# A change to a kernel

A Trainium2 kernel in raw Bass. Each change is traced through the code before it is run; then its result is given, and at the end why.

## The inputs

From the reference program:

~~~python
kernel_name = 'mk_adj_ffn_d1_adj_r2_495cfe'
_drawn_inputs = setup_inputs
def setup_inputs(seed: int=0):
    np.random.seed(seed)
    _w = jnp.asarray
    def _rec_inputs():
        import jax
        import jax.numpy as jnp
        _gk = jax.random.key(seed)
        x = 4.136e-05 + 0.9999 * jax.random.normal(jax.random.fold_in(_gk, 1), (2048, 256), jnp.float32)
        _a = jax.random.bernoulli(jax.random.fold_in(_gk, 2), 0.00195312, (2048, 2048))
        _a = jnp.logical_or(_a, jnp.swapaxes(_a, -1, -2))
        _af = _a.astype(jnp.float32)
        adj = _af
        return (x, adj)
    x, adj = _rec_inputs()
    def _L0_gnn_setup():
        import jax, jax.numpy as jnp
        import numpy as np
        N = 8192
        D_IN = 256
        D_OUT = 256
        AVG_DEG = 32.0
        key = jax.random.key(seed)
        k1, k2, k3, k4 = jax.random.split(key, 4)
        p = AVG_DEG / N
        adjacency = (jax.random.uniform(k1, (N, N)) < p).astype(jnp.float32)
        adjacency = jnp.maximum(adjacency, adjacency.T)
        node_degree = jnp.sum(adjacency, axis=1, keepdims=True) + 1.0
        x = jax.random.normal(k2, (N, D_IN), dtype=jnp.float32)
        W = jax.random.normal(k3, (D_IN, D_OUT), dtype=jnp.float32) * (1.0 / np.sqrt(D_IN))
        b = jax.random.normal(k4, (D_OUT,), dtype=jnp.float32) * 0.01
        return {'x': x, 'adjacency': adjacency, 'node_degree': node_degree, 'W': W, 'b': b}
    _L0_gnn_all = _L0_gnn_setup()
    _L0_gnn_in = {k: v for k, v in _L0_gnn_all.items() if k in ('W', 'b')}
    del _L0_gnn_all
    def _L0_ffn_setup():
        import jax, jax.numpy as jnp
        import numpy as np
        E = 8
        K = 1
        D = 256
        I = 1024
        B, T = (2, 1024)
        key = jax.random.key(seed)
        ks = jax.random.split(key, 7)
        s = 0.02
        x = jax.random.normal(ks[0], (B, T, D), jnp.float32)
        gate_w = jax.random.normal(ks[1], (E, D), jnp.float32) * s
        w1 = jax.random.normal(ks[2], (E, I, D), jnp.float32) * s
        w2 = jax.random.normal(ks[3], (E, D, I), jnp.float32) * s
        w3 = jax.random.normal(ks[4], (E, I, D), jnp.float32) * s
        sw1 = jax.random.normal(ks[5], (I, D), jnp.float32) * s
        sw2 = jax.random.normal(ks[6], (D, I), jnp.float32) * s
        return {'x': x, 'gate_w': gate_w, 'w1': w1, 'w2': w2, 'w3': w3, 'sw1': sw1, 'sw2': sw2}
    _L0_ffn_all = _L0_ffn_setup()
    _L0_ffn_in = {k: v for k, v in _L0_ffn_all.items() if k in ('gate_w', 'w1', 'w2', 'w3', 'sw1', 'sw2')}
    del _L0_ffn_all
    return {'x': x, 'adj': adj, 'L0_gnn_W': _L0_gnn_in['W'], 'L0_gnn_b': _L0_gnn_in['b'], 'L0_ffn_gate_w': _L0_ffn_in['gate_w'], 'L0_ffn_w1': _L0_ffn_in['w1'], 'L0_ffn_w2': _L0_ffn_in['w2'], 'L0_ffn_w3': _L0_ffn_in['w3'], 'L0_ffn_sw1': _L0_ffn_in['sw1'], 'L0_ffn_sw2': _L0_ffn_in['sw2']}
def setup_inputs(seed=0):
    import zlib
    import numpy as np
    out = dict(_drawn_inputs(seed))
    spreads = {}
    factors = {'L0_gnn_b': 8.0}
    for name, (base, spread) in spreads.items():
        noise = np.random.default_rng([zlib.crc32(name.encode()), seed]).standard_normal(out[name].shape)
        drawn = base * np.exp(spread * noise) if base else spread * noise
        out[name] = jnp.asarray(drawn.astype(out[name].dtype))
    for name, factor in factors.items():
        out[name] = (out[name] * factor).astype(out[name].dtype)
    return out
~~~

## The kernel

This version passes the check below. Parts that the changes do not touch are left out, as marked.

~~~python
from contextlib import ExitStack
import concourse.bass as bass
from concourse import mybir
F32 = mybir.dt.float32
F32R = mybir.dt.float32r
BF16 = mybir.dt.bfloat16
I32 = mybir.dt.int32
U32 = mybir.dt.uint32
ALU = mybir.AluOpType
ACT = mybir.ActivationFunctionType
AX_X = mybir.AxisListType.X
P = 128
BANK = 512
EPS = 1e-5
def gnn_moe(nc, x_in, adj_t, w_in, b_in, gate_t, experts, sw1_t, sw2_t, out):
    N, D = x_in.shape
    E = gate_t.shape[1]
    I = sw1_t.shape[1]
    NT = N // P
    KD = D // P
    NI = I // P
    QT = BANK // P
    NQ = NT // QT
    CJ = 2
    NC = NT // CJ
    RAW = 4
    TURN = NT - 4
    AR = 4
    HALF = 2 * P
    NB = 2 * NQ * NI
    STEPS = NT + E - 1
    WCOL = experts.shape[2]
    W2AT = 2 * KD * I
    EC = 12
    ECW = WCOL // EC
    ER = 4
    EP = [0, W2AT // 4, W2AT, WCOL]
# ... lines 38 to 40 left out
    sorted_x = nc.dram_tensor("sorted_x", (STEPS * P, D), F32, kind="Internal").ap()
    sorted_y = nc.dram_tensor("sorted_y", (STEPS * P, D), F32, kind="Internal").ap()
    base = (nc.sbuf_base + 31) // 32 * 32
# ... lines 44 to 55 left out
    resid = place("resid", [P, NT, D], F32)
    norm = place("norm", [P, NT, D], F32)
# ... lines 58 to 65 left out
    ident = place("ident", [P, P], F32)
    ident_r = place("ident_r", [P, P], F32R)
    ones = place("ones", [P, P], BF16)
    before = place("before", [P, P], BF16)
# ... lines 70 to 76 left out
    stats = place("stats", [P, QT, 6], F32)
# ... lines 78 to 80 left out
    deg = place("deg", [P, QT], F32)
    dinv2 = place("dinv2", [P, QT], F32)
# ... lines 83 to 117 left out
    eraw = place("eraw", [P, ER, ECW], F32)
    zeros = place("zeros", [P, D], F32, zero_at)
    front = [top[0]]
    ering = place("ering", [P, 2, 2, WCOL], F32R)
# ... lines 122 to 127 left out
    w_raw = place("w_raw", [P, KD, D], F32, front)
    w_hi = place("w_hi", [P, KD, D], F32R, front)
# ... lines 130 to 134 left out
    agg = place("agg", [P, QT, D], F32, agg_at)
    count = place("count", [P, 2, CJ, BANK], BF16, front)
    assert front[0] <= top[0], (front[0], top[0])
    with ExitStack() as ctx:
        bank = [ctx.enter_context(nc.psum_tensor(f"bank{i}", [P, BANK], F32)) for i in range(8)]
        def sem(name):
            return ctx.enter_context(nc.semaphore(name))
        x_loaded = [sem(f"x_loaded{g}") for g in range(NQ)]
        bias_loaded = sem("bias_loaded")
        w_loaded = sem("w_loaded")
        shared_loaded = sem("shared_loaded")
        gate_loaded = sem("gate_loaded")
        adj_loaded = [sem(f"adj_loaded{r}") for r in range(RAW)]
        pad_zeroed = sem("pad_zeroed")
        consts = sem("consts")
        pool_self = sem("pool_self")
        dve_consts = sem("dve_consts")
        split_hi = sem("split_hi")
# ... lines 153 to 165 left out
        bias_added = sem("bias_added")
        adj_hi_ok = sem("adj_hi_ok")
        adj_lo_ok = sem("adj_lo_ok")
        adj_counted = sem("adj_counted")
        agg_tile = sem("agg_tile")
# ... lines 171 to 177 stand in the diff
        xfT_lo_ok = sem("xfT_lo_ok")
        logit_ps = sem("logit_ps")
        logit_ok = sem("logit_ok")
        sh_ps = sem("sh_ps")
        sh_gelu = sem("sh_gelu")
# ... lines 183 to 185 left out
        sh_free = sem("sh_free")
# ... lines 187 to 193 left out
        ehi_loaded = [sem(f"ehi_loaded{h}") for h in range(3)]
        eraw_loaded = [sem(f"eraw_loaded{s}") for s in range(ER)]
        elo_ok = sem("elo_ok")
# ... lines 197 to 213 left out
        def acc(it):
            return bank[it]
# ... lines 216 to 219 left out
        def _(sp):
# ... lines 221 to 224 left out
            def chunk(q, c, n):
                if n is not None:
                    sp.wait_ge(adj_lo_ok, (n - RAW + 1) * CJ)
                    sp.wait_ge(adj_counted, (n - RAW + 1) * CJ)
                src = adj_t[c * CJ * P:(c + 1) * CJ * P, bass.ds(q * BANK, BANK)]
                sp.dma_start(araw[:, c % RAW, :, :], src.rearrange("(j p) i -> p j i", p=P)
                             ).then_inc(adj_loaded[c % RAW], 16)
            for c in range(NC):
                chunk(0, c, c if c >= RAW else None)
            with sp.Fori(1, NQ) as q:
                for c in range(NC):
                    chunk(q, c, q * NC + c)
            sp.wait_ge(pad_zeroed, 16)
            for e in range(E):
                for c in range(EC):
                    n = e * EC + c
                    if n >= ER:
                        sp.wait_ge(elo_ok, n - ER + 1)
                    sp.dma_start(eraw[:, c % ER, :], experts[e, :, c * ECW:(c + 1) * ECW]
                                 ).then_inc(eraw_loaded[c % ER], 16)
            for q in range(NQ):
                sp.wait_ge(out_ok, QT * (q + 1))
                sp.dma_start(out[q * QT * P:(q + 1) * QT * P, :].rearrange("(t p) d -> p t d", p=P),
                             resid[:, q * QT:(q + 1) * QT, :]).then_inc(out_stored, 16)
            sp.wait_ge(out_stored, 16 * NQ)
        @block.gpsimd
        def _(pool):
            selfs = [0]
            def then_wait(ins):
                selfs[0] += 1
                ins.then_inc(pool_self, 1)
                pool.wait_ge(pool_self, selfs[0])
            then_wait(pool.memset(ident[:], 0.0))
            pool.affine_select(out=ident[:], in_=ident[:], compare_op=ALU.not_equal, fill=1.0, base=0,
                               pattern=[[-1, P]], channel_multiplier=1).then_inc(consts, 1)
            pool.memset(zeros[:], 0.0).then_inc(consts, 1)
            then_wait(pool.memset(ones[:], 1.0))
            pool.affine_select(out=before[:], in_=ones[:], compare_op=ALU.is_gt, fill=0.0, base=0,
                               pattern=[[1, P]], channel_multiplier=-1).then_inc(consts, 1)
            then_wait(pool.memset(upto[:], 1.0))
            pool.affine_select(out=upto[:], in_=upto[:], compare_op=ALU.is_ge, fill=0.0, base=0,
                               pattern=[[1, E], [-1, E]], channel_multiplier=0).then_inc(consts, 1)
            pool.iota(e_less[:], pattern=[[0, NT], [1, E]], base=-E, channel_multiplier=0,
                      allow_small_or_imprecise_dtypes=True).then_inc(consts, 1)
            pool.iota(k128[:], pattern=[[0, E], [P, NT]], base=0, channel_multiplier=0,
# ... lines 270 to 279 stand in the diff
                                   a_hi[:, u % AR, :].bitcast(F32), ALU.subtract).then_inc(adj_lo_ok, 1)
            def first_lows():
                pool.wait_ge(bias_loaded, 16)
                for t in range(NT):
                    adj_low(t % (RAW * CJ), t)
                    pool.wait_ge(z_copied, t + 1)
                    pool.tensor_tensor(norm[:, t, :], norm[:, t, :], bias[:], ALU.add).then_inc(bias_added, 1)
            def shared_lows(first, n):
                with pool.Fori(0, n // 2) as m:
                    for u in range(2):
# ... lines 290 to 331 stand in the diff
                    expert(pair * 2 + u, u, last)
            for s in range(2):
                pool.wait_ge(y_stored[s], 16 * ((STEPS + 1 - s) // 2))
            for t in range(NT):
                pool.indirect_dma_start(out=norm[:, t, :], out_offset=None, in_=sorted_y,
                                        in_offset=bass.IndirectOffsetOnAxis(ap=pos[:, t:t + 1], axis=0)
                                        ).then_inc(gathered[t // QT], 16)
        @block.scalar
        def _(act):
            act.dma_start(bias[:], b_in.rearrange("(a d) -> a d", a=1).partition_broadcast(P)
                          ).then_inc(bias_loaded, 16)
            act.dma_start(w_raw[:], w_in.rearrange("(k p) n -> p k n", p=P)).then_inc(w_loaded, 16)
# ... lines 344 to 356 stand in the diff
            def xn_high(t):
                act.wait_ge(xnT_ps, t + 1)
                if t >= 2:
                    act.wait_ge(z_ps, t - 1)
                act.activation(xnT_hi[:, t % 2], bank[4 + t % 2][:, 0:D].rearrange("p (k n) -> p k n", k=KD),
                               ACT.Copy).then_inc(xnT_hi_ok, 1)
            def z_high(t):
                act.wait_ge(z_ps, t + 1)
                act.activation(zz[:, t, 0, :], bank[6 + t % 2][:, 0:D], ACT.Copy).then_inc(z_hi_ok, 1)
                act.activation(norm[:, t, :], bank[6 + t % 2][:, 0:D], ACT.Copy).then_inc(z_copied, 1)
            def adj_high(u, loads, used):
                act.wait_ge(adj_loaded[u // CJ], loads * 16)
# ... lines 369 to 381 stand in the diff
            def adj_highs(q, first, last):
# ... lines 383 to 394 stand in the diff
                    act.activation(two_tiles(xfT_hi, q, b),
                                   bank[4 + b][:, :].rearrange("p (t k n) -> p t k n", t=2, k=KD),
                                   ACT.Copy).then_inc(xfT_hi_ok, 1)
            def shared_blocks(first, n):
                def one(u, m, early):
                    act.wait_ge(sh_ps, m + 1)
                    if not early:
                        act.wait_ge(sh_lo, m - 1)
                    act.activation(gel[:, u, :], bank[4 + u][:, 0:HALF], ACT.Gelu).then_inc(sh_gelu, 1)
                    act.wait_ge(sh_gelu, m + 1)
                    if not early:
                        act.wait_ge(sh_used, m - 1)
                    act.activation(gel_hi[:, u, :], gel[:, u, :], ACT.Copy).then_inc(sh_hi, 1)
                skip = 2 if first == 0 else 0
                for m in range(skip):
                    one(m, m, True)
                with act.Fori(0, (n - skip) // 2) as m:
                    for u in range(2):
# ... lines 413 to 432 stand in the diff
            act.wait_ge(top1_ok, 1)
            act.activation(wt_e[:], wt_d[:], ACT.Exp).then_inc(exp_ok, 1)
            def load_rows(s, u, dep):
                if dep is not None:
                    act.wait_ge(xsT_ps, dep)
                act.dma_start(xs[:, u, :], sorted_x[bass.ds(s * P, P), :]).then_inc(xs_loaded[u], 16)
            def rows_high(n):
                act.wait_ge(xsT_ps, n)
                act.activation(xsT_hi[:], bank[7][:, 0:D].rearrange("p (k n) -> p k n", k=KD), ACT.Copy
# ... lines 442 to 446 left out
            def y_copy(s, u, reuse):
# ... lines 448 to 450 left out
                act.activation(ysb[:, u, :], bank[6][:, 0:D], ACT.Copy).then_inc(y_copied, 1)
            def hid_highs(s):
                for h in range(IH):
                    act.wait_ge(hidT_ps, s * IH + (h + 1))
                    act.activation(hidT_hi[:, h * 4:(h + 1) * 4, :],
                                   bank[4 + h][:, :].rearrange("p (k n) -> p k n", n=P), ACT.Copy
                                   ).then_inc(hidT_hi_ok, 1)
            def y_store(s, u):
                act.wait_ge(y_ok, s + 1)
                act.dma_start(sorted_y[bass.ds(s * P, P), :], ysb[:, u, :]).then_inc(y_stored[u], 16)
            def step(s, u, i):
                if not isinstance(s, int) or s + 2 < STEPS:
                    load_rows(s + 2, 1 - u, s + 1)
                silus(s)
                if not isinstance(s, int) or s + 1 < STEPS:
                    rows_high(s + 2)
                y_copy(s - 1, u, None if isinstance(i, int) and i == 0 else i)
# ... lines 468 to 479 left out
            with act.Fori(1, (STEPS - 3) // 2) as i:
                for u in range(2):
                    step(i * 2 + (1 + u), u, i)
            for u in range(2):
                step(STEPS - 2 + u, u, (STEPS - 3) // 2)
            y_copy(STEPS - 1, 0, (STEPS - 1) // 2)
            y_store(STEPS - 1, 0)
        @block.vector
        def _(dve):
            selfs = [0]
            def chained(ins):
                selfs[0] += 1
                ins.then_inc(dve_self, 1)
            def settle():
                dve.wait_ge(dve_self, selfs[0])
# ... lines 495 to 506 stand in the diff
                settle()
                for i, t in enumerate(tiles_of):
                    dve.tensor_scalar(norm[:, t, :], resid[:, t, :], mv[:, i, 0:1], rstd[:, i:i + 1],
                                      ALU.subtract, ALU.mult).then_inc(ln_ready, 1)
            def group(q):
                return range(q * QT, (q + 1) * QT)
            def xn_low(t):
                dve.wait_ge(xnT_hi_ok, t + 1)
                dve.tensor_tensor(xnT_lo[:, t % 2], bank[4 + t % 2][:, 0:D].rearrange("p (k n) -> p k n", k=KD),
                                  xnT_hi[:, t % 2].bitcast(F32), ALU.subtract).then_inc(xnT_lo_ok, 1)
            def z_low(t):
                dve.wait_ge(z_hi_ok, t + 1)
                dve.wait_ge(z_copied, t + 1)
                dve.tensor_tensor(zz[:, t, 1, :], bank[6 + t % 2][:, 0:D], zz[:, t, 0, :].bitcast(F32),
                                  ALU.subtract).then_inc(z_ok, 1)
            def count_chunk(q, r, loads, n, first):
                dve.wait_ge(adj_loaded[r], loads * 16)
                into = count[:, q % 2, :, :]
                if first:
                    dve.tensor_scalar(into, araw[:, r, :, :], 0.0, None, ALU.not_equal).then_inc(adj_counted, CJ)
                else:
                    dve.wait_ge(adj_counted, n * CJ)
# ... lines 529 to 535 stand in the diff
            dve.tensor_tensor(w_lo[:], w_raw[:], w_hi[:].bitcast(F32), ALU.subtract).then_inc(split_lo, 1)
            xn_low(0)
# ... lines 538 to 551 stand in the diff
            def split_shared():
                dve.wait_ge(split_hi, 3)
                dve.tensor_tensor(gate_r[:, :, E:2 * E], gate_raw[:], gate_r[:, :, 0:E].bitcast(F32),
                                  ALU.subtract).then_inc(split_lo, 1)
                dve.wait_ge(split_hi, 5)
                dve.tensor_tensor(sw1_lo[:], sw1_raw[:], sw1_hi[:].bitcast(F32), ALU.subtract
                                  ).then_inc(split_lo, 1)
                dve.tensor_tensor(sw2_r[:, :, 1, :], sw2_raw[:], sw2_r[:, :, 0, :].bitcast(F32),
                                  ALU.subtract).then_inc(split_lo, 1)
            def count_chunks(q, first, last):
                for c in range(first, last):
                    n = q * NC + c
# ... lines 564 to 582 stand in the diff
                                                     ALU.max, ALU.add))
                settle()
            def xfT_lows(q):
                for b in range(2):
                    dve.wait_ge(xfT_hi_ok, 2 * q + b + 1)
                    dve.tensor_tensor(two_tiles(xfT_lo, q, b),
                                      bank[4 + b][:, :].rearrange("p (t k n) -> p t k n", t=2, k=KD),
                                      two_tiles(xfT_hi, q, b).bitcast(F32),
                                      ALU.subtract).then_inc(xfT_lo_ok, 1)
            def logits(q):
# ... lines 593 to 595 left out
                for b in range(2):
                    chained(dve.tensor_copy(logit[:, q * QT + 2 * b:q * QT + 2 * b + 2, :], part(b, 1)))
                settle()
                for b in range(2):
                    at = logit[:, q * QT + 2 * b:q * QT + 2 * b + 2, :]
                    dve.tensor_tensor(at, part(b, 0), at, ALU.add).then_inc(logit_ok, 1)
            def add_shared(hq):
                dve.wait_ge(sh_used, (hq + 1) * NI)
                for k in range(2):
                    chained(dve.tensor_tensor(resid[:, hq * 2 + k, :], bank[6 + k][:, 0:D],
                                              resid[:, hq * 2 + k, :], ALU.add))
                settle()
# ... lines 608 to 633 stand in the diff
            dve.wait_ge(logit_ok, 2 * NQ)
            dve.wait_ge(consts, 7)
            def step(ins):
                chained(ins)
                settle()
            def over_e(ap):
                return ap.rearrange("p (t a) -> p t a", a=1).to_broadcast([P, NT, E])
            step(dve.tensor_reduce(top1[:], logit[:], AX_X, ALU.max))
            step(dve.tensor_tensor(hot[:], logit[:], over_e(top1[:]), ALU.is_equal))
            step(dve.tensor_tensor(r_a[:], hot[:], e_less[:], ALU.mult))
# ... lines 644 to 646 left out
            dve.tensor_tensor(wt_d[:], top1[:], top1[:], ALU.subtract).then_inc(top1_ok, 1)
# ... lines 648 to 650 left out
            step(dve.tensor_tensor(rank[:], bank[1][:, 0:NT * E].rearrange("p (t e) -> p t e", e=E),
                                   scan[:, 0, ZT:, :], ALU.subtract))
            a = 0
            for sh in (1, 2, 4, 8):
                step(dve.tensor_tensor(scan[:, 1 - a, ZT:, :], scan[:, a, ZT:, :],
                                       scan[:, a, ZT - sh:ZT - sh + NT, :], ALU.add))
                a = 1 - a
            total = scan[:, a, ZT + NT - 1, :]
            step(dve.tensor_tensor(r_e[:], total.rearrange("p (e a) -> p e a", a=1).to_broadcast([P, E, NT]),
                                   k128[:], ALU.is_gt))
            step(dve.tensor_reduce(tiles[:], r_e[:], AX_X, ALU.add))
            step(dve.tensor_tensor(r_e[:, :, 0:E],
                                   tiles[:].rearrange("p (a e) -> p a e", a=1).to_broadcast([P, E, E]),
                                   upto[:], ALU.mult))
            step(dve.tensor_reduce(ends[:], r_e[:, :, 0:E], AX_X, ALU.add))
            step(dve.tensor_tensor(ebase[:], ends[:], tiles[:], ALU.subtract))
            step(dve.tensor_tensor(r_a[:], scan[:, a, ZT:, :], rank[:], ALU.add))
            step(dve.tensor_scalar(ebase[:], ebase[:], float(P), None, ALU.mult))
            step(dve.tensor_tensor(r_a[:], r_a[:],
                                   ebase[:].rearrange("p (a e) -> p a e", a=1).to_broadcast([P, NT, E]), ALU.add))
            step(dve.tensor_tensor(r_a[:], r_a[:], hot[:], ALU.mult))
            step(dve.tensor_reduce(pos_f[:], r_a[:], AX_X, ALU.add))
            dve.tensor_copy(pos[:], pos_f[:]).then_inc(routed, 1)
            step(dve.tensor_tensor(r_s[:], ends[:].rearrange("p (a e) -> p a e", a=1).to_broadcast([P, STEPS, E]),
                                   s_iota[:], ALU.is_le))
            step(dve.tensor_reduce(step_f[:], r_s[:], AX_X, ALU.add))
            step(dve.tensor_scalar(step_i[:], step_f[:], float(E - 1), None, ALU.min))
            step(dve.tensor_scalar(step_slot[:], step_i[:], 1, None, ALU.bitwise_and))
            step(dve.tensor_scalar(step_f[:], step_f[:], float(E - 1), float(EC), ALU.min, ALU.mult))
            step(dve.tensor_scalar(step_chunks[:], step_f[:], float(EUP), None, ALU.add))
            dve.tensor_scalar(end_i[:], ends[:], 1.0, None, ALU.add).then_inc(routed, 1)
            add_shared(2 * NQ - 3)
            for m in range(NB - 2 * NI, NB):
                if m == NB - NI + 2:
                    add_shared(2 * NQ - 2)
# ... lines 686 to 691 stand in the diff
            dve.tensor_tensor(wt[:], wt_e[:], wt_r[:], ALU.mult).then_inc(wt_ok, 1)
            def rows_low(n):
                dve.wait_ge(xsT_hi_ok, n)
                dve.tensor_tensor(xsT_lo[:], bank[7][:, 0:D].rearrange("p (k n) -> p k n", k=KD),
                                  xsT_hi[:].bitcast(F32), ALU.subtract).then_inc(xsT_lo_ok, 1)
            def hids(s):
                for h in range(IH):
                    dve.wait_ge(silu_ok, s * IH + (h + 1))
                    dve.tensor_tensor(hid[:, h * BANK:(h + 1) * BANK], bank[2 + h][:, :],
                                      sil[:, h * BANK:(h + 1) * BANK], ALU.mult).then_inc(hid_ok, 1)
            def hid_lows(s):
                for h in range(IH):
                    dve.wait_ge(hidT_hi_ok, s * IH + (h + 1))
                    dve.tensor_tensor(hidT_lo[:, h * 4:(h + 1) * 4, :],
                                      bank[4 + h][:, :].rearrange("p (k n) -> p k n", n=P),
                                      hidT_hi[:, h * 4:(h + 1) * 4, :].bitcast(F32), ALU.subtract
                                      ).then_inc(hidT_lo_ok, 1)
            def y_add(s, u):
                dve.wait_ge(y_copied, s + 1)
                dve.tensor_tensor(ysb[:, u, :], bank[6][:, D:2 * D], ysb[:, u, :], ALU.add).then_inc(y_ok, 1)
# ... lines 712 to 721 left out
            with dve.Fori(0, (STEPS - 3) // 2) as i:
                for u in range(2):
                    one_step(i * 2 + (1 + u), u, True)
            for u in range(2):
                one_step(STEPS - 2 + u, u, u == 0)
            y_add(STEPS - 1, (STEPS - 1) % 2)
            dve.wait_ge(wt_ok, 1)
            for q in range(NQ):
                dve.wait_ge(gathered[q], 16 * QT)
                for t in group(q):
                    dve.scalar_tensor_tensor(resid[:, t, :], norm[:, t, :], wt[:, t:t + 1], resid[:, t, :],
                                             ALU.mult, ALU.add).then_inc(out_ok, 1)
        @block.tensor
        def _(pe):
            shared_blocks_before = {q: 2 * q * NI if q < NQ - 1 else (2 * NQ - 3) * NI for q in range(NQ)}
            shared_halves_before = {q: 2 * q if q < NQ - 1 else 2 * NQ - 3 for q in range(NQ)}
            def transposes(into, source):
                for k in range(KD):
                    ins = pe.transpose(into[:, k * P:(k + 1) * P], source[:, k * P:(k + 1) * P], ident[:])
                return ins
            def xn_transpose(t):
# ... lines 743 to 745 left out
                transposes(bank[4 + t % 2], norm[:, t, :]).then_inc(xnT_ps, 1)
            def z_tile(t):
# ... lines 748 to 752 left out
                for k in range(KD):
                    for a, w in ((xnT_hi, w_hi), (xnT_lo, w_hi), (xnT_hi, w_lo)):
                        ins = pe.matmul(bank[6 + t % 2][:, 0:D], a[:, t % 2, k, :], w[:, k, :],
                                        start=n == 0, stop=n == 3 * KD - 1)
                        n += 1
                ins.then_inc(z_ps, 1)
            def agg_part(j, s, n, first=False):
# ... lines 760 to 765 stand in the diff
                                    start=False, stop=False)
                ins.then_inc(agg_tile, 1)
            def agg_end(q):
                for it in range(QT):
                    ins = pe.matmul(acc(it)[:, :], ident_r[:], zz[:, q * QT + it, :, :].rearrange("p h d -> p (h d)"),
# ... lines 771 to 781 stand in the diff
            pe.wait_ge(split_lo, 1)
            xn_transpose(0)
            for t in range(NT):
                if t + 1 < NT:
                    xn_transpose(t + 1)
                z_tile(t)
                if t >= 2:
                    pe.wait_ge(z_ok, t - 1)
                    agg_part(t - 2, (t - 2) % AR, t - 2, t == 2)
            for t in range(NT - 2, NT):
                pe.wait_ge(z_ok, t + 1)
                agg_part(t, t % AR, t)
# ... lines 794 to 800 stand in the diff
                    for u in range(AR):
                        agg_part(c * AR + u, u, c * AR + (q * NT + u))
# ... lines 803 to 808 stand in the diff
                    pe.wait_ge(sh_gelu, shared_blocks_before[q])
                for it in range(QT):
                    t = q * QT + it
                    pe.wait_ge(ln_ready, NT + t + 1)
                    ins = transposes(bank[4 + it // 2][:, (it % 2) * D:(it % 2 + 1) * D], norm[:, t, :])
                    if it % 2:
                        ins.then_inc(xfT_ps, 1)
# ... lines 816 to 823 stand in the diff
                    for k in range(KD):
                        for a in (xfT_hi, xfT_lo):
                            ins = pe.matmul(bank[6 + it // 2][:, (it % 2) * HALF:(it % 2 + 1) * HALF],
                                            a[:, q % 2, k, it * P:(it + 1) * P],
                                            gate_r[:, k, :], start=n == 0, stop=n == 2 * KD - 1)
                            n += 1
                ins.then_inc(logit_ps, 1)
            def shared_up(m):
                hq, ib = m // NI, m % NI
# ... lines 833 to 836 left out
                for k in range(KD):
                    for w, a in ((sw1_hi, xfT_hi), (sw1_hi, xfT_lo), (sw1_lo, xfT_hi)):
                        ins = pe.matmul(bank[4 + m % 2][:, 0:HALF], w[:, k, ib * P:(ib + 1) * P],
# ... lines 840 to 842 left out
                ins.then_inc(sh_ps, 1)
            def shared_down(m):
                hq, ib = m // NI, m % NI
                if ib == 0 and hq:
                    pe.wait_ge(sh_free, hq * 2)
                pe.wait_ge(sh_lo, m + 1)
                for k in range(2):
                    pe.matmul(bank[6 + k][:, :], gel_hi[:, m % 2, k * P:(k + 1) * P],
                              sw2_r[:, ib, :, :].rearrange("p h d -> p (h d)"), start=ib == 0, stop=False)
                    ins = pe.matmul(bank[6 + k][:, 0:D], gel_lo[:, m % 2, k * P:(k + 1) * P],
                                    sw2_r[:, ib, 0, :], start=False, stop=ib == NI - 1)
                ins.then_inc(sh_used, 1)
            def shared(first, n, between=None):
                for m in range(first, first + n + 2):
                    if between and m == first + 6:
                        between()
                    if m < first + n:
                        shared_up(m)
                    if m >= first + 2:
                        shared_down(m - 2)
            for q in range(1, NQ):
                agg_quarter(q)
                pe.wait_ge(split_lo, 4)
                gate(q - 1)
                pe.wait_ge(logit_ok, 2 * q)
                shared((q - 1) * 2 * NI, 2 * NI if q < NQ - 1 else NI)
            xf_transposes(NQ - 1)
            gate(NQ - 1)
            pe.wait_ge(logit_ok, 2 * NQ)
            def ranks():
                pe.wait_ge(hot_ok, 1)
                flat = hot_b[:].rearrange("p t e -> p (t e)")
                pe.matmul(bank[0][:, 0:NT * E], ones[:], flat, start=True, stop=True)
                pe.matmul(bank[1][:, 0:NT * E], before[:], flat, start=True, stop=True).then_inc(rank_ps, 1)
            shared((2 * NQ - 3) * NI, 3 * NI, ranks)
# ... lines 878 to 880 left out
            def up(s):
                chunks = pe.value_load(step_chunks[0:1, bass.ds(s, 1)], min_val=EUP, max_val=E * EC)
                slot = pe.value_load(step_slot[0:1, bass.ds(s, 1)], min_val=0, max_val=1)
                pe.wait_ge(elo_ok, chunks)
                pe.wait_ge(xsT_lo_ok, s + 1)
                for h in range(IH):
                    if not isinstance(s, int) or s > 0:
                        pe.wait_ge(hid_ok, s * IH + (h - 1))
                    for w in range(2):
                        n = 0
                        for k in range(KD):
                            at = (w * KD + k) * I + h * BANK
                            for a, part in ((xsT_hi, 0), (xsT_lo, 0), (xsT_hi, 1)):
                                ins = pe.matmul(bank[2 * w + h][:, :], a[:, k, :],
                                                ering[:, bass.ds(slot, 1), part, at:at + BANK].rearrange(
# ... lines 896 to 898 left out
                    ins.then_inc(up_ps, 1)
            def hid_transposes(s):
                for h in range(IH):
                    pe.wait_ge(hid_ok, s * IH + (h + 1))
                    for k in range(NI // IH):
                        ins = pe.transpose(bank[4 + h][:, k * P:(k + 1) * P],
                                           hid[:, h * BANK + k * P:h * BANK + (k + 1) * P], ident[:])
                    ins.then_inc(hidT_ps, 1)
            def down(s):
                chunks = pe.value_load(step_chunks[0:1, bass.ds(s, 1)], min_val=EUP, max_val=E * EC)
                slot = pe.value_load(step_slot[0:1, bass.ds(s, 1)], min_val=0, max_val=1)
                pe.wait_ge(elo_ok, chunks + (EC - EUP))
                if not isinstance(s, int) or s > 0:
                    pe.wait_ge(y_ok, s)
                for k in range(NI):
                    if k % (NI // IH) == 0:
                        pe.wait_ge(hidT_lo_ok, s * IH + (k // (NI // IH) + 1))
                    w2 = ering[:, bass.ds(slot, 1), :, W2AT + k * D:W2AT + (k + 1) * D].rearrange("p a h n -> p (a h) n")
                    pe.matmul(bank[6][:, :], hidT_hi[:, k, :], w2, start=k == 0, stop=False)
                    ins = pe.matmul(bank[6][:, 0:D], hidT_lo[:, k, :],
# ... lines 919 to 921 left out
                ins.then_inc(steps_done, 1)
            pe.wait_ge(sh_free, 2 * 2 * NQ)
            pe.transpose(bank[7][:, 0:P], ident[:], ident[:]).then_inc(steps_done, 1)
# ... lines 925 to 928 left out
            def one_step(s, u, loads):
# ... lines 930 to 932 left out
                else:
                    pe.transpose(bank[7][:, 0:P], ident[:], ident[:]).then_inc(xsT_ps, 1)
# ... lines 935 to 972 left out
~~~

## The check

Each version is built for the chip and then run in the instruction-level simulator with its race detector on. The run must end, and the outputs must be finite and agree with the reference within bounds. A version can fail by a data race, a semaphore race, a deadlock, NaN or inf, wrong values, a read of memory that it has not written, or a refusal by the build. The simulator fills memory that was never written with NaN and refuses most reads of bytes that still belong to an earlier tile.

## Change 1, to the kernel above

~~~diff
--- before.py
+++ after.py
@@ -171,7 +171,7 @@
         agg_sum = sem("agg_sum")
         deg_ps = sem("deg_ps")
         dinv_ok = sem("dinv_ok")
-        agg_scaled = sem("agg_scaled")
+        agg_copied = sem("agg_copied")
         agg_free = sem("agg_free")
         xfT_ps = sem("xfT_ps")
         xfT_hi_ok = sem("xfT_hi_ok")
@@ -270,10 +270,9 @@
                       allow_small_or_imprecise_dtypes=True).then_inc(consts, 1)
             pool.iota(s_iota[:], pattern=[[1, STEPS], [0, E]], base=0, channel_multiplier=0,
                       allow_small_or_imprecise_dtypes=True).then_inc(consts, 1)
-            def adj_lows(q):
-                with pool.Fori(0, NC // RAW) as c:
-                    for u in range(RAW * CJ):
-                        adj_low(u, c * (RAW * CJ) + (q * NT + u))
+            def adj_lows(q, first, last):
+                for j in range(first, last):
+                    adj_low(j % (RAW * CJ), q * NT + j)
             def adj_low(u, n):
                 pool.wait_ge(adj_hi_ok, n + 1)
                 pool.tensor_tensor(a_lo[:, u % AR, :], araw[:, u // CJ, u % CJ, :],
@@ -290,42 +289,45 @@
                         pool.wait_ge(sh_hi, m * 2 + (first + u + 1))
                         pool.tensor_tensor(gel_lo[:, u, :], gel[:, u, :], gel_hi[:, u, :].bitcast(F32),
                                            ALU.subtract).then_inc(sh_lo, 1)
+            def expert_high(e, slot, h):
+                src = experts[bass.ds(e, 1), :, :].rearrange("a p n -> (a p) n")
+                pool.dma_start(ering[:, slot, 0, EP[h]:EP[h + 1]], src[:, EP[h]:EP[h + 1]]
+                               ).then_inc(ehi_loaded[h], 16)
             def expert(e, slot, last=None):
-                src = experts[bass.ds(e, 1), :, :].rearrange("a p n -> (a p) n")
-                def high(h):
-                    pool.dma_start(ering[:, slot, 0, EP[h]:EP[h + 1]], src[:, EP[h]:EP[h + 1]]
-                                   ).then_inc(ehi_loaded[h], 16)
                 if last is not None:
                     pool.wait_ge(xsT_ps, last)
-                high(0)
-                high(1)
+                expert_high(e, slot, 0)
+                expert_high(e, slot, 1)
                 for c in range(EC):
                     if c * ECW == EP[2] // 2:
                         if last is not None:
                             pool.wait_ge(steps_done, last)
-                        high(2)
+                        expert_high(e, slot, 2)
                     if c * ECW in EP:
                         pool.wait_ge(ehi_loaded[EP.index(c * ECW)], e * 16 + 16)
                     pool.wait_ge(eraw_loaded[c % ER], (e * (EC // ER) + (c // ER + 1)) * 16)
                     pool.tensor_tensor(ering[:, slot, 1, c * ECW:(c + 1) * ECW], eraw[:, c % ER, :],
                                        ering[:, slot, 0, c * ECW:(c + 1) * ECW].bitcast(F32),
                                        ALU.subtract).then_inc(elo_ok, 1)
-            for q in range(NQ):
-                if q:
-                    adj_lows(q)
-                else:
-                    first_lows()
-                if q:
-                    shared_lows((q - 1) * 2 * NI, 2 * NI if q < NQ - 1 else NI)
+            first_lows()
+            adj_lows(1, 0, AR)
+            for q in range(1, NQ):
+                adj_lows(q, AR, NT)
+                shared_lows((q - 1) * 2 * NI, NI)
+                if q < NQ - 1:
+                    adj_lows(q + 1, 0, AR)
+                    shared_lows((q - 1) * 2 * NI + NI, NI)
             pool.wait_ge(agg_free, NT)
+            for h in range(3):
+                expert_high(0, 0, h)
             shared_lows((2 * NQ - 3) * NI, NI)
             pool.wait_ge(pad_zeroed, 16)
             pool.wait_ge(routed, 2)
             for t in range(NT):
                 pool.indirect_dma_start(out=sorted_x, out_offset=bass.IndirectOffsetOnAxis(ap=pos[:, t:t + 1], axis=0),
                                         in_=norm[:, t, :], in_offset=None).then_inc(scattered, 16)
-            for e in range(2):
-                expert(e, e)
+            pool.wait_ge(elo_ok, EC)
+            expert(1, 1)
             with pool.Fori(1, E // 2) as pair:
                 for u in range(2):
                     last = pool.value_load(end_i[0:1, bass.ds(pair * 2 + (u - 2), 1)], min_val=1, max_val=STEPS + 1)
@@ -344,13 +346,6 @@
             act.dma_start(gate_raw[:], gate_t.rearrange("(k p) n -> p k n", p=P)).then_inc(gate_loaded, 16)
             act.dma_start(sw1_raw[:], sw1_t.rearrange("(k p) n -> p k n", p=P)).then_inc(shared_loaded, 16)
             act.dma_start(sw2_raw[:], sw2_t.rearrange("(k p) n -> p k n", p=P)).then_inc(shared_loaded, 16)
-            act.wait_ge(consts, 2)
-            act.dma_start(sorted_x.rearrange("(s p) d -> p s d", p=P),
-                          zeros[:, :].rearrange("p (a d) -> p a d", a=1).to_broadcast([P, STEPS, D])
-                          ).then_inc(pad_zeroed, 16)
-            act.activation(ident_r[:], ident[:], ACT.Copy).then_inc(split_hi, 1)
-            act.wait_ge(w_loaded, 16)
-            act.activation(w_hi[:], w_raw[:], ACT.Copy).then_inc(split_hi, 1)
             def stds(k):
                 act.wait_ge(var_ready, QT * (k + 1))
                 act.activation(std[:], mv[:, :, 1], ACT.Sqrt, bias=eps[:, 0:1]).then_inc(std_ready, 1)
@@ -369,13 +364,20 @@
                 if used is not None:
                     act.wait_ge(agg_tile, used)
                 act.activation(a_hi[:, u % AR, :], araw[:, u // CJ, u % CJ, :], ACT.Copy).then_inc(adj_hi_ok, 1)
-            act.wait_ge(dve_consts, 2)
+            act.wait_ge(dve_consts, 1)
             stds(0)
+            act.activation(ident_r[:], ident[:], ACT.Copy).then_inc(split_hi, 1)
+            act.wait_ge(w_loaded, 16)
+            act.activation(w_hi[:], w_raw[:], ACT.Copy).then_inc(split_hi, 1)
             xn_high(0)
+            act.wait_ge(consts, 2)
+            act.dma_start(sorted_x.rearrange("(s p) d -> p s d", p=P),
+                          zeros[:, :].rearrange("p (a d) -> p a d", a=1).to_broadcast([P, STEPS, D])
+                          ).then_inc(pad_zeroed, 16)
             for t in range(NT):
                 if t + 1 < NT:
                     xn_high(t + 1)
-                if t % QT == 0 and t // QT + 1 < NQ:
+                if t % QT == 2 and t // QT + 1 < NQ:
                     stds(t // QT + 1)
                 adj_high(t % (RAW * CJ), t // (RAW * CJ) + 1, t - AR + 1 if t >= AR else None)
                 z_high(t)
@@ -383,12 +385,10 @@
                 for j in range(first, last):
                     n = q * NT + j
                     adj_high(n % (RAW * CJ), n // (RAW * CJ) + 1, n - AR + 1)
-            def scale_sums(q):
+            def copy_sums(q):
                 act.wait_ge(agg_sum, q + 1)
-                act.wait_ge(dinv_ok, q + 1)
                 for it in range(QT):
-                    act.activation(agg[:, it, :], acc(it)[:, 0:D], ACT.Copy, scale=dinv2[:, it:it + 1]
-                                   ).then_inc(agg_scaled, 1)
+                    act.activation(agg[:, it, :], acc(it)[:, 0:D], ACT.Copy).then_inc(agg_copied, 1)
             def xfT_highs(q):
                 for b in range(2):
                     act.wait_ge(xfT_ps, 2 * q + b + 1)
@@ -413,20 +413,25 @@
                         one(u, m * 2 + (first + skip + u), False)
             def split_shared():
                 act.wait_ge(gate_loaded, 16)
+                act.wait_ge(dve_consts, 2)
                 act.activation(gate_r[:, :, 0:E], gate_raw[:], ACT.Copy).then_inc(split_hi, 1)
                 act.wait_ge(shared_loaded, 32)
                 act.activation(sw1_hi[:], sw1_raw[:], ACT.Copy).then_inc(split_hi, 1)
                 act.activation(sw2_r[:, :, 0, :], sw2_raw[:], ACT.Copy).then_inc(split_hi, 1)
-            scale_sums(0)
+            copy_sums(0)
+            adj_highs(1, 0, AR)
             for q in range(1, NQ):
                 if q == 1:
                     split_shared()
-                adj_highs(q, 0, TURN)
+                adj_highs(q, AR, TURN)
                 stds(NQ + q - 1)
                 xfT_highs(q - 1)
                 adj_highs(q, TURN, NT)
-                scale_sums(q)
-                shared_blocks((q - 1) * 2 * NI, 2 * NI if q < NQ - 1 else NI)
+                copy_sums(q)
+                shared_blocks((q - 1) * 2 * NI, NI)
+                if q < NQ - 1:
+                    adj_highs(q + 1, 0, AR)
+                    shared_blocks((q - 1) * 2 * NI + NI, NI)
             stds(2 * NQ - 1)
             xfT_highs(NQ - 1)
             shared_blocks((2 * NQ - 3) * NI, 3 * NI)
@@ -495,12 +500,16 @@
             dve.memset(eps[:], EPS).then_inc(dve_consts, 1)
             dve.memset(gate_r[:].bitcast(F32), 0.0).then_inc(dve_consts, 1)
             chained(dve.memset(scan[:], 0.0))
-            def variances(k, tiles_of):
-                for i, t in enumerate(tiles_of):
-                    chained(dve.bn_stats(stats[:, i, :], resid[:, t, :]))
+            def statistics(tiles_of, first, last):
+                for i in range(first, last):
+                    chained(dve.bn_stats(stats[:, i, :], resid[:, tiles_of[i], :]))
+            def aggregates():
                 settle()
-                for i, t in enumerate(tiles_of):
+                for i in range(QT):
                     dve.bn_aggr(mv[:, i, :], stats[:, i, :]).then_inc(var_ready, 1)
+            def variances(tiles_of):
+                statistics(tiles_of, 0, QT)
+                aggregates()
             def normalize(k, tiles_of):
                 dve.wait_ge(std_ready, k + 1)
                 chained(dve.reciprocal(rstd[:], std[:]))
@@ -529,7 +538,7 @@
                     dve.scalar_tensor_tensor(into, araw[:, r, :, :], 0.0, into, ALU.not_equal, ALU.add
                                              ).then_inc(adj_counted, CJ)
             dve.wait_ge(x_loaded[0], 16)
-            variances(0, group(0))
+            variances(group(0))
             normalize(0, group(0))
             dve.wait_ge(w_loaded, 16)
             dve.wait_ge(split_hi, 2)
@@ -538,14 +547,17 @@
             for t in range(NT):
                 if t + 1 < NT:
                     xn_low(t + 1)
-                if t % QT == 0 and t // QT + 1 < NQ:
-                    g = t // QT + 1
+                g, i = t // QT + 1, t % QT
+                if g < NQ and i == 0:
                     dve.wait_ge(x_loaded[g], 16)
                     dve.wait_ge(ln_ready, g * QT)
-                    variances(g, group(g))
+                if g < NQ and i < 2:
+                    statistics(group(g), 2 * i, 2 * i + 2)
+                elif g < NQ and i == 2:
+                    aggregates()
                 z_low(t)
-                if t % QT == 0 and t // QT + 1 < NQ:
-                    normalize(t // QT + 1, group(t // QT + 1))
+                if g < NQ and i == 2:
+                    normalize(g, group(g))
                 if t % CJ == CJ - 1:
                     c = t // CJ
                     count_chunk(0, c % RAW, c // RAW + 1, c, c == 0)
@@ -564,19 +576,21 @@
                     count_chunk(q, c % RAW, n // RAW + 1, n, c == 0)
             def inverse_degree(q):
                 dve.wait_ge(deg_ps, q + 1)
-                chained(dve.tensor_scalar(deg[:], bank[6][:, 0:QT], 1.0, None, ALU.max))
+                chained(dve.tensor_scalar(deg[:], bank[5][:, 0:QT], 1.0, None, ALU.max))
                 settle()
                 dve.reciprocal(dinv2[:], deg[:]).then_inc(dinv_ok, 1)
             def finish_gnn(q):
+                for it in range(QT):
+                    dve.wait_ge(agg_copied, q * QT + it + 1)
+                    dve.tensor_tensor(agg[:, it, :], acc(it)[:, D:2 * D], agg[:, it, :], ALU.add
+                                      ).then_inc(agg_free, 1)
+                inverse_degree(q)
+                dve.wait_ge(agg_free, (q + 1) * QT)
                 dve.wait_ge(dinv_ok, q + 1)
                 dve.wait_ge(bias_added, (q + 1) * QT)
-                for it in range(QT):
-                    dve.wait_ge(agg_scaled, q * QT + it + 1)
-                    dve.scalar_tensor_tensor(agg[:, it, :], acc(it)[:, D:2 * D], dinv2[:, it:it + 1],
-                                             agg[:, it, :], ALU.mult, ALU.add).then_inc(agg_free, 1)
-                dve.wait_ge(agg_free, (q + 1) * QT)
                 for it, t in enumerate(group(q)):
-                    chained(dve.tensor_tensor(agg[:, it, :], agg[:, it, :], norm[:, t, :], ALU.add))
+                    chained(dve.scalar_tensor_tensor(agg[:, it, :], agg[:, it, :], dinv2[:, it:it + 1],
+                                                     norm[:, t, :], ALU.mult, ALU.add))
                 settle()
                 for it, t in enumerate(group(q)):
                     chained(dve.scalar_tensor_tensor(resid[:, t, :], agg[:, it, :], 0.0, resid[:, t, :],
@@ -608,26 +622,24 @@
                 for k in range(2):
                     dve.tensor_tensor(resid[:, hq * 2 + k, :], bank[6 + k][:, D:2 * D],
                                       resid[:, hq * 2 + k, :], ALU.add).then_inc(sh_free, 1)
-            inverse_degree(0)
             finish_gnn(0)
             for q in range(1, NQ):
                 count_chunks(q, 0, RAW)
                 if q > 1:
                     dve.wait_ge(ln_ready, NT + (q - 1) * QT)
-                variances(NQ + q - 1, group(q - 1))
+                variances(group(q - 1))
                 if q == 1:
                     split_shared()
                 normalize(NQ + q - 1, group(q - 1))
                 xfT_lows(q - 1)
                 count_chunks(q, RAW, NC)
-                inverse_degree(q)
                 logits(q - 1)
                 finish_gnn(q)
                 add_shared(2 * (q - 1))
                 if q < NQ - 1:
                     add_shared(2 * (q - 1) + 1)
             dve.wait_ge(ln_ready, NT + (NQ - 1) * QT)
-            variances(2 * NQ - 1, group(NQ - 1))
+            variances(group(NQ - 1))
             normalize(2 * NQ - 1, group(NQ - 1))
             xfT_lows(NQ - 1)
             logits(NQ - 1)
@@ -686,6 +698,14 @@
                 dve.wait_ge(sh_hi, m + 1)
                 dve.tensor_tensor(gel_lo[:, m % 2, :], gel[:, m % 2, :], gel_hi[:, m % 2, :].bitcast(F32),
                                   ALU.subtract).then_inc(sh_lo, 1)
+                c = m - (NB - 2 * NI)
+                if c < EC:
+                    if c * ECW in EP:
+                        dve.wait_ge(ehi_loaded[EP.index(c * ECW)], 16)
+                    dve.wait_ge(eraw_loaded[c % ER], (c // ER + 1) * 16)
+                    dve.tensor_tensor(ering[:, 0, 1, c * ECW:(c + 1) * ECW], eraw[:, c % ER, :],
+                                      ering[:, 0, 0, c * ECW:(c + 1) * ECW].bitcast(F32),
+                                      ALU.subtract).then_inc(elo_ok, 1)
             add_shared(2 * NQ - 1)
             dve.wait_ge(exp_ok, 1)
             step(dve.reciprocal(wt_r[:], wt_e[:]))
@@ -760,6 +780,8 @@
                 pe.wait_ge(adj_lo_ok, n + 1)
                 zt = zz[:, bass.ds(j, 1), :, :].rearrange("p a h d -> p (a h d)")
                 for it in range(QT):
+                    if first and not (isinstance(n, int) and n == 0):
+                        pe.wait_ge(agg_free, n // NT * QT - QT + it + 1)
                     pe.matmul(acc(it)[:, :], a_hi[:, s, it * P:(it + 1) * P], zt,
                               start=first, stop=False)
                     ins = pe.matmul(acc(it)[:, 0:D], a_lo[:, s, it * P:(it + 1) * P], zt[:, 0:D],
@@ -771,11 +793,9 @@
                                     start=False, stop=True)
                 ins.then_inc(agg_sum, 1)
                 pe.wait_ge(adj_counted, (q + 1) * NT)
-                if q >= 2:
-                    pe.wait_ge(sh_free, shared_halves_before[q - 1] * 2)
                 for it in range(QT):
                     for j in range(CJ):
-                        ins = pe.matmul(bank[6][:, it:it + 1], count[:, q % 2, j, it * P:(it + 1) * P],
+                        ins = pe.matmul(bank[5][:, it:it + 1], count[:, q % 2, j, it * P:(it + 1) * P],
                                         ones[:, 0:1], start=j == 0, stop=j == CJ - 1)
                 ins.then_inc(deg_ps, 1)
             pe.wait_ge(consts, 3)
@@ -794,7 +814,6 @@
             pe.wait_ge(z_copied, NT)
             agg_end(0)
             def agg_quarter(q):
-                pe.wait_ge(agg_free, q * QT)
                 for u in range(AR):
                     agg_part(u, u, q * NT + u, u == 0)
                 with pe.Fori(1, TURN // AR) as c:
@@ -803,6 +822,7 @@
                 xf_transposes(q - 1)
                 for j in range(TURN, NT):
                     agg_part(j, j % AR, q * NT + j)
+                pe.wait_ge(xfT_lo_ok, 2 * q)
                 agg_end(q)
             def xf_transposes(q):
                 if q > 0:
@@ -816,8 +836,6 @@
             def gate(q):
                 if q > 0:
                     pe.wait_ge(sh_free, shared_halves_before[q] * 2)
-                if q < NQ - 1:
-                    pe.wait_ge(dinv_ok, q + 2)
                 for it in range(QT):
                     pe.wait_ge(xfT_lo_ok, 2 * q + it // 2 + 1)
                     n = 0
~~~

### Trace

**Step 1. The hunks in order.** Sizes: NT=16, QT=4, NQ=4, NC=8, AR=4, TURN=12, NI=8, EC=12, ECW=512, EP=[0,1024,4096,6144].
- Semaphore `agg_scaled` becomes `agg_copied`.
- Pool `adj_lows` is unrolled over a tile range.
- `expert_high` is split out. The Pool order changes, and expert 0's high DMAs are issued after `agg_free` reaches NT.
- ACT loses the early `consts` wait, the pad DMA and the two splits. They return in another order, with `ident_r` before `wait_ge(consts, 2)`.
- `stds` moves to t%4==2.
- `scale_sums` becomes `copy_sums`, without `dinv_ok`.
- The `dve_consts` 2 wait moves into `split_shared`. Shared blocks are halved around `adj_highs(q+1, 0, AR)`.
- DVE statistics are spread over t%4 = 0, 1, 2.
- The degree moves from bank 6 to bank 5, and `inverse_degree` moves inside `finish_gnn`, after the adds that increment `agg_free`.
- DVE makes expert 0's lows, into `ering` slot 0.
- PE waits on `agg_free` per bank, drops the `sh_free` wait before the degree matmuls and the `dinv_ok` wait in `gate`, and adds a wait on `xfT_lo_ok` of 2q.

**Step 2. Pool and ACT look-ahead.** Can the new order stall? For q=1 the second half of the shared blocks follows tiles 0..3 of q=2, so n=32..35. `adj_high` waits for `agg_tile` n-3 = 29..32, all incremented by quarter 1. Chunk loads n=16 and 17 need `adj_lo_ok` and `adj_counted` of 26 and 28, both reached in quarter 1. Pool's lows need only those highs. At the other end, q=3 has no look-ahead, and its 8 shared blocks match `shared(32, 8)` on PE. No cycle appears.

**Step 3. The DVE statistics.** At t=0, `statistics(group(1), 0, 2)`; at t=1, tiles 2 and 3; at t=2, `aggregates`, which settles first. `stats` is overwritten next at t=4, and `mv` next at t=6. ACT's `stds(1)`, issued at t=2 before `z_high(2)`, waits for `var_ready` 8. DVE's `aggregates` precedes `z_low(2)`, so it does not need `z_high(2)`. `xn_high(3)` uses group 0, already normalized. The next group's first tile, t=4, is needed by `xn_high(4)` at t=3, after `normalize` at t=2. This closes.

**Step 4. ACT start-up.** The new lines are:
`act.wait_ge(dve_consts, 1)`, `stds(0)`, `act.activation(ident_r[:], ident[:], ACT.Copy)`, and only after `xn_high(0)` comes `act.wait_ge(consts, 2)`.
`ident` is written by Pool: a memset, then `affine_select(...).then_inc(consts, 1)`. Does anything else order ACT's read behind that write?
- `dve_consts` 1 comes from DVE's memset of `eps`, which waits for nothing.
- `stds(0)` waits for `var_ready` 4. That follows `dve.wait_ge(x_loaded[0], 16)`, bn_stats and bn_aggr, none of which waits for `consts` or any other Pool semaphore.
- The producer of `x_loaded` stands in SP's or ACT's left-out lines; no printed wait ties it to Pool.
- ACT's earlier DMA issues have no wait.

The removed block held `act.wait_ge(consts, 2)` ahead of this copy. Now the Pool write and the ACT read of `ident` have no edge between them. Engines run independently and synchronize only through semaphores (the Trainium skill, "The Big Picture"). In time the x load probably lets Pool finish first, so the values may be right. The ordering is still absent.

**Step 5. Does `xn_high(0)` order it after all?** It waits for `xnT_ps` 1, which PE gives after `pe.wait_ge(consts, 3)`. That wait comes after the `ident_r` copy in ACT's program order, so it protects only later instructions. Step 4 stands. `w_hi` is covered by its own `w_loaded` wait.

**Step 6. The degree in bank 5, before its write.** For q=0 the last users of bank 5 are `xn_high(15)` and `xn_low(15)`, and PE's later waits include `z_ok` 16, which follows them. For q=1, `pe.wait_ge(xfT_lo_ok, 2)` covers both xfT lows of quarter 0, and those wait for the highs. Quarter 3 waits for 6. The write side is sound.

**Step 7. The degree in bank 5, after its write.** What keeps PE off bank 5 until DVE has read it? At q=1 the PE order is `agg_end(1)` with `deg_ps` 2, `gate(0)`, `wait_ge(logit_ok, 2)`, `shared_up(0)` into bank 4, `shared_up(1)` into `bank[5][:, 0:256]`. The DVE order is `logits(0)`, then `finish_gnn(1)`: four adds behind `agg_copied` 5..8, then `inverse_degree(1)` reading `bank[5][:, 0:4]`. `logit_ok` 2 is therefore incremented before that read.

The `dinv_ok` wait in `gate` is gone, and no printed PE wait replaces it. The lines left out of `shared_up` are not visible, but the old code had its guard in `gate`. On the printed lines PE overwrites columns 0:4 while DVE may still need them. The PSUM page adds that a TensorE write with a VectorE read on one bank and quadrant is a collision. The degree could also become a wrong value. For q=0 the next bank 5 writer is `xf_transposes(0)`, behind `ln_ready`, so only q>=1 is exposed.

**Step 8. Expert 0 loaded early.** `pool.wait_ge(agg_free, NT)` now precedes `inverse_degree(3)` and DVE's reads of `agg`. The old order made `deg_ps` precede `agg_free`; now the last degree matmuls may still read `count` at that point. `ering` covers the front region, `count` included, but the highs of slot 0 fill only its first 24,576 bytes. The offsets of `count` and `agg` are set in left-out lines, so this remains undecided. DVE's lows into slot 0 come after `finish_gnn(3)` on DVE and carry waits on `ehi_loaded` and `eraw_loaded`. The counts fit: 12 increments of `elo_ok`, then `pool.wait_ge(elo_ok, EC)` before `expert(1, 1)`.

**Step 9. The accumulator banks.** `agg_part` with `first` at n=16 waits for `agg_free` 1, 2, 3, 4 for banks 0..3, and n=48 for 9..12. Each add follows its ACT copy through `agg_copied`. The new `scalar_tensor_tensor` has SBUF operands and a `[P,1]` scalar, which is legal. Mathematically, (hi+lo)*dinv2 + norm equals the former sum.

**Step 10. Weighing.** The unguarded read of `ident` in step 4 is met first, at start-up, and does not depend on a timing outcome to be unordered. The overwrite of the bank 5 degree from step 7 is a second conflict of the same class. No deadlock was found. A race report is forecast, most probably on `ident`.

Verdict before the run: it fails with a data race (chance of passing: 5 in 100).

### Result

The version failed with a data race.

~~~text
RaceCondition: Single-core race (core 0)
READ(ident_59) without proper synchronization with prior op WRITE(ident_59) which is Pool instruction #7, but this READ is only synchronized with Pool instructions through #4.
Prior Instruction I-445 :  PL TensorScalarAffineSelect out=[dt.float32@ident_59_set:[[128, 128], [1, 128]]] in=[R[Pool_val_1065353216_446], dt.float32@ident_59_set:[[128, 128], [1, 128]]] base=0 pattern=[[-1, 128]] channel_multiplier=1 compare_op=AluOpType.not_equal fill_value=nan  update:S[consts]++1
Current Instruction I-1031 : ACT Activation out=[dt.float32r@ident_r_60_set:[[128, 128], [1, 128]]] in=[dt.float32@ident_59_set:[[128, 128], [1, 128]], 0, 1, 0] func=ActivationFunctionType.Copy  update:S[split_hi]++1
~~~

## Trying a fix

Step 4 found it: the message's prior write is Pool #7, the `affine_select` into `ident`, and ACT's `ident_r` copy I-1031 reaches Pool only through #4. The moved `wait_ge(consts, 2)` must precede that copy. Step 7's dropped `dinv_ok` guard is the same slip; bank 5 needs it after `gate`.

~~~diff
--- before.py
+++ after.py
@@ -367,9 +367,9 @@
             act.wait_ge(dve_consts, 1)
             stds(0)
+            act.wait_ge(consts, 2)
             act.activation(ident_r[:], ident[:], ACT.Copy).then_inc(split_hi, 1)
             act.wait_ge(w_loaded, 16)
             act.activation(w_hi[:], w_raw[:], ACT.Copy).then_inc(split_hi, 1)
             xn_high(0)
-            act.wait_ge(consts, 2)
             act.dma_start(sorted_x.rearrange("(s p) d -> p s d", p=P),
                           zeros[:, :].rearrange("p (a d) -> p a d", a=1).to_broadcast([P, STEPS, D])
@@ -884,4 +884,5 @@
                 gate(q - 1)
                 pe.wait_ge(logit_ok, 2 * q)
+                pe.wait_ge(dinv_ok, q + 1)
                 shared((q - 1) * 2 * NI, 2 * NI if q < NQ - 1 else NI)
             xf_transposes(NQ - 1)
~~~

`consts` 2 covers the writes of `ident` and `zeros`, and Pool reaches it without waiting for ACT. `dinv_ok` q+1 follows DVE's read of bank 5. It stands after `gate(q - 1)`, which DVE's `logits(q - 1)` needs first, so no cycle arises: ACT's `copy_sums(q)` needs only `agg_sum`. The remaining risk is expert 0's early load over the front region, whose offsets are not printed; its first 24,576 bytes likely miss `count`. Chance of passing: 80 in 100.

The patched version passed the check.

The run confirms that no race remains on `ident`; the patched version was not run on a chip. The `consts` hunks cure the fault. "must precede that copy" is too strict: a wait for 1 there would do; 2 also awaits the memset of `zeros`. The `dinv_ok` hunk, not run alone, gives up overlap of PE's shared blocks with DVE's adds before `inverse_degree(q)`. That `logits` waits for `gate`, that `shared_up` has no guard of its own on bank 5, and `count`'s place rest on left-out lines.

## Why change 1 failed

The deciding rule is that engines synchronize only through semaphores (the Trainium skill, "The Big Picture"). Before the change, `act.wait_ge(consts, 2)` stood ahead of the copy and covered the increment attached to Pool's `affine_select`.

A chip has the same missing edge: a late Pool would give a wrong `ident_r`, which `agg_end` multiplies by. The x load and statistics likely hide it in ordinary timing (not run).

The trace in hindsight. The forecast was right, and by the reported cause. Step 4 decided it and step 5 rightly refused `xn_high(0)` as cover.

Recounted: `adj_lo_ok` 26 and 28, `agg_free` 1..4 and 9..12, and the 24,576 bytes of highs.

Step 7's second conflict, PE overwriting the degree in bank 5, was not reported. In the patched version PE waits for `dinv_ok` q+1 before `shared`. Whether the checker would report it alone is not run; `shared_up`'s left-out lines were rightly flagged.

Step 8 left `count` and `agg` open on left-out offsets. In the patched version `inverse_degree(3)` still follows the last `agg_free`, and `agg` is still read after it. The run reported no conflict on either.

To carry over. When a change reorders an engine's start-up code, list every operand read ahead of a moved wait and find, for each, a semaphore chain from its writer. When a matmul result moves to another PSUM bank, check that the next writer of that bank waits for its reader.
